# A change to a kernel

A Trainium2 kernel in Tile. Each change is traced through the code before it is run; then its result is given, and at the end why.

## The inputs

The reference program's inputs, by name, type and shape:

~~~text
x: float32 [8, 256, 512]
ctx_2048: float32 [8, 256, 512]
L0_xattn_Wq: float32 [512, 512]
L0_xattn_Wk: float32 [128, 512]
L0_xattn_Wv: float32 [128, 512]
L0_xattn_Wfc: float32 [512, 512]
L0_xattn_bfc: float32 [512]
L0_ffn_gate_weight: float32 [8, 512]
L0_ffn_gate_w: float32 [8, 352, 512]
L0_ffn_up_w: float32 [8, 352, 512]
L0_ffn_down_w: float32 [8, 512, 352]
L0_ffn_sh_gate_w: float32 [704, 512]
L0_ffn_sh_up_w: float32 [704, 512]
L0_ffn_sh_down_w: float32 [512, 704]
~~~

## The kernel

This version passes the check below.

~~~python
from contextlib import ExitStack
import concourse.bass as bass
import concourse.tile as tile
from concourse import mybir
from concourse.masks import make_identity
from concourse._compat import with_exitstack
F32 = mybir.dt.float32
I32 = mybir.dt.int32
ENG = mybir.EngineType
AF = mybir.ActivationFunctionType
ALU = mybir.AluOpType
AX = mybir.AxisListType
P = 128
B, S, D = 8, 256, 512
NT = B * S
NTT = NT // P
NC = D // P
QC = S // P
H, KVH, HD = 32, 8, 16
GH = H // KVH
NG = KVH // 4
KA = HD + 1
N_EXP, F = 8, 352
FS = 704
N_SH = FS // F
FCH = [(0, 128), (128, 128), (256, 96)]
TB = 512
NTB = NT // TB
TOP_K = 2
S_R = NT + P
N_TILE = TOP_K * NT // P - 1 + N_EXP
W = 528
W_ID = D + N_EXP
EPS = 1e-5
PSUM = bass.MemoryType.PSUM
PAUSE = 0.01, False
@with_exitstack
def xattn_ffn(
    ctx: ExitStack,
    tc: tile.TileContext,
    x: bass.AP,
    ctxT: bass.AP,
    wq: bass.AP,
    wkv: bass.AP,
    wfc: bass.AP,
    bfc: bass.AP,
    wgate: bass.AP,
    wsg: bass.AP,
    wsd: bass.AP,
    wgu: bass.AP,
    wd: bass.AP,
    out: bass.AP,
):
    nc = tc.nc
    ctx.enter_context(tc.manual_schedule(engines={ENG.PE, ENG.Activation, ENG.DVE, ENG.SP}))
    keep = ctx.enter_context(tc.tile_pool(name="keep", bufs=1))
    dram = ctx.enter_context(tc.tile_pool(name="dram", bufs=1, space=bass.MemoryType.DRAM))
    ps_m = ctx.enter_context(tc.tile_pool(name="ps_m", bufs=3, space=PSUM))
    right = ctx.enter_context(ExitStack())
    left = ctx.enter_context(ExitStack())
    ident = keep.tile([P, P], F32, name="ident")
    make_identity(nc, ident)
    t_exp = keep.tile([P, N_TILE], I32, name="t_exp")
    t_row = keep.tile([P, N_TILE], I32, name="t_row")
    t_one = keep.tile([P, N_TILE, N_EXP], F32, name="t_one")
    rows = dram.tile([N_EXP * S_R + P, W], F32, name="rows")
    feed = Shared(right, tc, ps_m, wsg, wsd, out)
    tail = attention(
        left, tc, ps_m, feed, x, ctxT, wq, wkv, wfc, bfc, wgate, out, ident,
        rows, t_exp, t_row, t_one,
    )
    left.close()
    routed(ctx, tc, ps_m, wgu, wd, ident, rows, t_exp, t_row, t_one, out, tail, right)
class Shared:
    TOTAL = (6 * 2 + 2 * 3) * 1.72
    def __init__(self, ph, tc, ps_m, wsg, wsd, out):
        self.nc, self.ps_m, self.wsg, self.wsd, self.out = tc.nc, ps_m, wsg, wsd, out
        wp = ph.enter_context(tc.tile_pool(name="wsh", bufs=1, side="right"))
        self.sums = ph.enter_context(tc.tile_pool(name="sums", bufs=2, side="right"))
        self.act = ph.enter_context(tc.tile_pool(name="act", bufs=1, side="right"))
        self.work = ph.enter_context(tc.tile_pool(name="sg", bufs=2, side="right"))
        self.gu = [
            [wp.tile([P, NC, F], F32, name=f"{n}{e}") for n in ("gate", "up")] for e in range(N_SH)
        ]
        self.down = [wp.tile([P, len(FCH), D], F32, name=f"wsd{e}") for e in range(N_SH)]
        self.hT, self.acc = {}, {}
    def load(self):
        nc = self.nc
        for e in range(N_SH):
            for k in range(2):
                nc.sync.dma_start(self.gu[e][k], self.wsg[e, :, k])
        for e in range(N_SH):
            nc.sync.dma_start(self.down[e], self.wsd[e])
    def pieces(self, b):
        nc, ps_m = self.nc, self.ps_m
        hT = self.hT.pop(b)
        act = self.act.tile([P, N_SH, len(FCH), S], F32, tag="act", name=f"act{b}")
        for e in range(N_SH):
            for fc, (f0, fn) in enumerate(FCH):
                ps = ps_m.tile([P, 2, S], F32, tag="m", name=f"gu{b}_{e}_{fc}")
                for i in range(2):
                    for c in range(NC):
                        nc.tensor.matmul(
                            ps[:fn, i],
                            lhsT=self.gu[e][i][:, c, f0 : f0 + fn],
                            rhs=hT[:, c],
                            start=(c == 0),
                            stop=(c == NC - 1),
                        )
                    if i == 0:
                        yield 1.72, True
                sg = self.work.tile([P, S], F32, tag="sg", name=f"sg{b}_{e}_{fc}")
                nc.scalar.activation(sg[:fn], ps[:fn, 0], AF.Tanh, scale=0.5)
                nc.vector.scalar_tensor_tensor(
                    sg[:fn], sg[:fn], 1.0, ps[:fn, 0], ALU.add, ALU.mult
                )
                nc.vector.scalar_tensor_tensor(
                    act[:fn, e, fc], sg[:fn], 0.5, ps[:fn, 1], ALU.mult, ALU.mult
                )
                yield 1.72, False
        acc = self.acc.pop(b)
        for q in range(QC):
            ps = ps_m.tile([P, D], F32, tag="m", name=f"o{b}_{q}")
            for e in range(N_SH):
                for fc, (_, fn) in enumerate(FCH):
                    nc.tensor.matmul(
                        ps,
                        lhsT=act[:fn, e, fc, q * P : (q + 1) * P],
                        rhs=self.down[e][:fn, fc],
                        start=(e == 0 and fc == 0),
                        stop=(e == N_SH - 1 and fc == len(FCH) - 1),
                    )
                    if (e, fc) in ((0, 1), (1, 0)):
                        yield 1.72, True
            nc.vector.tensor_add(acc[q], ps, acc[q])
            t0 = (b * QC + q) * P
            nc.sync.dma_start(self.out[t0 : t0 + P, :], acc[q])
            yield 1.72, False
class Filler:
    def __init__(self, *stages):
        self.stages = [[g, total, 0.0, ahead] for g, total, ahead in stages]
        self.credit = 0.0
        self.last, self.open = None, False
    def total(self):
        return sum(s[1] for s in self.stages)
    def step(self):
        s = self.last
        if not self.open:
            others = [t for t in self.stages if t is not self.last]
            s = min(others or self.stages, key=lambda t: t[2] / (t[1] * t[3]))
        piece = next(s[0], None)
        if piece is None:
            self.stages.remove(s)
            return
        cost, self.open = piece
        s[2] += cost
        self.credit -= cost
        self.last = s
    def fill(self, amount):
        self.credit += amount
        while self.stages and self.credit > 0:
            self.step()
    def drain(self):
        self.fill(1e9)
class Copies:
    def __init__(self, nc):
        self.by = {"ACT": nc.scalar.copy, "DVE": nc.vector.tensor_copy}
        self.free = "ACT"
    def __call__(self, dst, src):
        self.by[self.free](dst, src)
def routed(ctx, tc, ps_m, wgu, wd, ident, rows, t_exp, t_row, t_one, out, tail, right):
    nc = tc.nc
    weights = ctx.enter_context(tc.tile_pool(name="weights", bufs=1, reuse_waits="tile"))
    early = ctx.enter_context(tc.tile_pool(name="early", bufs=2, reuse_waits="tile"))
    ps_g = ctx.enter_context(tc.tile_pool(name="ps_g", bufs=2, space=PSUM, reuse_waits="tile"))
    ps_y = ctx.enter_context(tc.tile_pool(name="ps_y", bufs=1, space=PSUM, reuse_waits="tile"))
    wgu_all = weights.tile([P, N_EXP, NC, 2 * F], F32, name="wgu_all")
    wd_all = weights.tile([P, N_EXP, len(FCH), D], F32, name="wd_all")
    because = "worked out on the chip, at most N_EXP - 1 and N_EXP * S_R"
    def value(table, i, engine, top):
        return nc.values_load(
            table[0:1, i : i + 1],
            engines=(engine,),
            min_val=0,
            max_val=top,
            skip_runtime_bounds_check_because=because,
        )
    def up_weights(e):
        nc.sync.dma_start(wgu_all[:, e], wgu[e])
    def down_weights(e):
        nc.sync.dma_start(wd_all[:, e], wd[e])
    xs, xTs, acts, aTs, exps, w1s, ids = {}, {}, {}, {}, {}, {}, {}
    def load(i):
        first = value(t_row, i, ENG.SP, N_EXP * S_R)
        xs[i] = early.tile([P, W], F32, tag="xs", bufs=3, name=f"xs{i}")
        nc.sync.dma_start(xs[i], rows[bass.ds(first, P), :])
    def turn(i):
        row = xs.pop(i)
        ps = ps_m.tile([P, NC, P], F32, tag="m", name=f"rx{i}")
        for c in range(NC):
            nc.tensor.transpose(ps[:, c], row[:, c * P : (c + 1) * P], ident)
        xTs[i] = early.tile([P, NC, P], F32, tag="xT", name=f"rxT{i}")
        nc.scalar.copy(xTs[i], ps)
        wt = early.tile([P, N_EXP], F32, tag="wt", name=f"rw{i}")
        nc.vector.tensor_mul(wt, row[:, D : D + N_EXP], t_one[:, i])
        w1s[i] = early.tile([P, 1], F32, tag="w1", bufs=5, name=f"rw1_{i}")
        nc.vector.tensor_reduce(w1s[i], wt, AX.X, ALU.add)
        ids[i] = early.tile([P, 1], I32, tag="id", bufs=6, name=f"rid{i}")
        nc.vector.tensor_copy(ids[i], row[:, W_ID : W_ID + 1].bitcast(I32))
    def up(i):
        e = exps[i] = value(t_exp, i, ENG.PE, min(i, N_EXP - 1))
        seen = wgu_all[:, : min(i + 1, N_EXP)]
        gu = [ps_g.tile([P, F], F32, tag=f"g{k}", name=f"rg{i}_{k}") for k in range(2)]
        xT = xTs.pop(i)
        for k in range(2):
            for c in range(NC):
                w = seen[:, bass.ds(e, 1), c, k * F : (k + 1) * F]
                nc.tensor.matmul(
                    gu[k],
                    lhsT=xT[:, c],
                    rhs=w.rearrange("p o f -> p (o f)"),
                    start=(c == 0),
                    stop=(c == NC - 1),
                )
        sg = work.tile([P, F], F32, tag="sg", name=f"rsg{i}")
        nc.scalar.activation(sg, gu[0], AF.Silu)
        acts[i] = work.tile([P, F], F32, tag="act", name=f"ract{i}")
        nc.vector.tensor_mul(acts[i], gu[1], sg)
    def turn_act(i):
        a = acts.pop(i)
        ps = ps_m.tile([P, len(FCH), P], F32, tag="m", name=f"ra{i}")
        for fc, (f0, fn) in enumerate(FCH):
            nc.tensor.transpose(ps[:fn, fc], a[:, f0 : f0 + fn], ident)
        aT = aTs[i] = work.tile([P, len(FCH), P], F32, tag="aT", name=f"raT{i}")
        nc.vector.tensor_copy(aT[:, :2], ps[:, :2])
        nc.vector.tensor_copy(aT[: FCH[2][1], 2], ps[: FCH[2][1], 2])
    def down(i):
        e = exps.pop(i)
        seen = wd_all[:, : min(i + 1, N_EXP)]
        o = ps_y.tile([P, D], F32, tag="y", name=f"ro{i}")
        aT = aTs.pop(i)
        for fc, (_, fn) in enumerate(FCH):
            w = seen[:fn, bass.ds(e, 1), fc]
            nc.tensor.matmul(
                o,
                lhsT=aT[:fn, fc],
                rhs=w.rearrange("p o d -> p (o d)"),
                start=(fc == 0),
                stop=(fc == len(FCH) - 1),
            )
        y = work.tile([P, D], F32, tag="y", bufs=3, name=f"ry{i}")
        nc.vector.tensor_scalar(y, o, w1s.pop(i), None, ALU.mult)
        nc.gpsimd.indirect_dma_start(
            out=out,
            out_offset=bass.IndirectOffsetOnAxis(ap=ids.pop(i), axis=0),
            in_=y,
            in_offset=None,
            compute_op=ALU.add,
        )
    up_weights(0)
    up_weights(1)
    advance(tail, 3)
    load(0)
    load(1)
    down_weights(0)
    down_weights(1)
    up_weights(2)
    down_weights(2)
    advance(tail, 12)
    turn(0)
    for _ in tail:
        pass
    right.close()
    work = ctx.enter_context(
        tc.tile_pool(name="rwork", bufs=2, side="right", reuse_waits="tile")
    )
    for i in range(N_TILE + 2):
        if i + 2 < N_TILE:
            load(i + 2)
        if i + 3 < N_EXP:
            up_weights(i + 3)
            down_weights(i + 3)
        if i + 1 < N_TILE:
            turn(i + 1)
        if i < N_TILE:
            up(i)
        if 0 <= i - 2:
            down(i - 2)
        if 0 <= i - 1 < N_TILE:
            turn_act(i - 1)
def advance(stage, n):
    for _ in range(n):
        next(stage)
def attention(
    ph, tc, ps_m, feed, x, ctxT, wq, wkv, wfc, bfc, wgate, out, ident,
    rows, t_exp, t_row, t_one,
):
    nc = tc.nc
    cp = ph.enter_context(tc.tile_pool(name="aconst", bufs=1))
    p1 = ph.enter_context(tc.tile_pool(name="p1", bufs=1))
    p2 = ph.enter_context(tc.tile_pool(name="p2", bufs=2))
    p3 = ph.enter_context(tc.tile_pool(name="p3", bufs=3))
    small = ph.enter_context(tc.tile_pool(name="small", bufs=2))
    late = ph.enter_context(tc.tile_pool(name="late", bufs=1))
    ps_s = ph.enter_context(tc.tile_pool(name="ps_s", bufs=1, space=PSUM))
    ps_av = ph.enter_context(tc.tile_pool(name="ps_av", bufs=1, space=PSUM))
    nc.scalar.preload_act_table_set("exp_and_others")
    before = late.tile([P, P], F32, name="before")
    ones = late.tile([P, P], F32, name="ones")
    nc.gpsimd.memset(ones, 1.0)
    nc.gpsimd.affine_select(
        out=before,
        in_=ones,
        compare_op=ALU.is_gt,
        fill=0.0,
        base=0,
        pattern=[[1, P]],
        channel_multiplier=-1,
    )
    numbers = late.tile([P, N_EXP + NTT], I32, name="numbers")
    nc.gpsimd.iota(numbers[:, :N_EXP], pattern=[[S_R, N_EXP]], base=0, channel_multiplier=0)
    nc.gpsimd.iota(numbers[:, N_EXP:], pattern=[[P, NTT]], base=0, channel_multiplier=1)
    number_f = late.tile([P, 1], F32, name="number_f")
    nc.vector.tensor_copy(number_f, numbers[:, N_EXP : N_EXP + 1])
    first = late.tile([P, N_EXP], F32, name="first")
    nc.vector.tensor_copy(first, numbers[:, :N_EXP])
    count = late.tile([P, N_EXP], F32, name="count")
    nc.gpsimd.memset(count, 0.0)
    empty = late.tile([P, W], F32, name="empty")
    nc.gpsimd.memset(empty, 0.0)
    nc.gpsimd.iota(
        empty[:, W_ID : W_ID + 1].bitcast(I32), pattern=[[0, 1]], base=NT, channel_multiplier=1
    )
    mhalf = late.tile([P, QC], F32, name="mhalf")
    nc.gpsimd.memset(mhalf, -0.5)
    lower = late.tile([P, N_EXP, N_EXP], F32, name="lower")
    nc.gpsimd.memset(lower, 1.0)
    nc.gpsimd.affine_select(
        out=lower,
        in_=lower,
        compare_op=ALU.is_gt,
        fill=0.0,
        base=0,
        pattern=[[1, N_EXP], [-1, N_EXP]],
        channel_multiplier=0,
    )
    nm = [cp.tile([P, NG, GH, P], F32, name=f"nm{qc}") for qc in range(QC)]
    for t in nm:
        nc.gpsimd.memset(t, 0.0)
    vs = [cp.tile([P, QC, KVH, 32], F32, name=f"v{i}") for i in range(3)]
    for t in vs:
        nc.gpsimd.memset(t, 1.0)
    qtok = [cp.tile([P, NG * GH, 4, 32], F32, name=f"qtok{qc}") for qc in range(QC)]
    for t in qtok:
        nc.gpsimd.memset(t, 0.0)
    ktok = cp.tile([P, QC, KVH, 32], F32, name="ktok")
    nc.gpsimd.memset(ktok, 1.0)
    def load_tiles(pool, b, key):
        tiles = []
        for q in range(QC):
            t = pool.tile([P, D], F32, tag=f"{key}{q}", bufs=2, name=f"{key}{b}_{q}")
            nc.sync.dma_start(t, x[(b * QC + q) * P : (b * QC + q + 1) * P, :])
            tiles.append(t)
        return tiles
    def load_batch(b):
        xt = load_tiles(p2, b, "x")
        cT = p2.tile([P, NC, S], F32, tag="cT", name=f"cT{b}")
        nc.sync.dma_start(cT, ctxT[b])
        return xt, cT
    loaded = {0: load_batch(0)}
    wkv_sb = cp.tile([P, NC, 2 * KVH * HD], F32, name="wkv_sb")
    nc.sync.dma_start(wkv_sb, wkv)
    wq_sb = cp.tile([P, NC, D], F32, name="wq_sb")
    nc.sync.dma_start(wq_sb, wq)
    loaded[1] = load_batch(1)
    bfc_sb = cp.tile([P, D], F32, name="bfc_sb")
    nc.sync.dma_start(bfc_sb, bfc.partition_broadcast(P))
    wg_sb = cp.tile([P, NC, N_EXP], F32, name="wg_sb")
    nc.sync.dma_start(wg_sb, wgate)
    wfc_sb = cp.tile([P, NC, D], F32, name="wfc_sb")
    nc.sync.dma_start(wfc_sb, wfc)
    nc.sync.dma_start(out[NT:, :], empty[:, :D])
    nc.sync.dma_start(rows[N_EXP * S_R :, :], empty)
    def layernorm(tiles, b, key, width):
        mv = small.tile([P, QC, 2], F32, tag=f"mv{key}", name=f"mv{key}{b}")
        for q in range(QC):
            st = small.tile([P, 6], F32, tag="st", name=f"st{key}{b}_{q}")
            nc.vector.bn_stats(st, tiles[q])
            nc.vector.bn_aggr(mv[:, q], st)
        rstd = small.tile([P, QC], F32, tag=f"rstd{key}", name=f"rstd{key}{b}")
        nc.vector.tensor_scalar(rstd, mv[:, :, 1], EPS, None, ALU.add)
        nc.gpsimd.tensor_tensor(rstd, rstd, mhalf, ALU.pow)
        normed = []
        for q in range(QC):
            n = small.tile([P, width], F32, tag=f"row{key}", name=f"ln{key}{b}_{q}")
            nc.vector.tensor_scalar(
                n[:, :D], tiles[q], mv[:, q, 0:1], rstd[:, q : q + 1], ALU.subtract, ALU.mult
            )
            normed.append(n)
        return normed
    def transposed(row, dst, name):
        ps = ps_m.tile([P, NC, P], F32, tag="m", name=name)
        for c in range(NC):
            nc.tensor.transpose(ps[:, c], row[:, c * P : (c + 1) * P], ident)
        copy(dst, ps)
    copy = Copies(nc)
    qTs, kTs, os_ = {}, {}, {}
    def project(b):
        xt, cT = loaded.pop(b)
        normed = layernorm(xt, b, "a", D)
        v = vs[b % 3]
        ps = ps_m.tile([P, QC, 2, KVH, HD], F32, tag="m", name=f"pkv{b}")
        for kc in range(QC):
            for c in range(NC):
                nc.tensor.matmul(
                    ps[:, kc].rearrange("p o g d -> p (o g d)"),
                    lhsT=cT[:, c, kc * P : (kc + 1) * P],
                    rhs=wkv_sb[:, c],
                    start=(c == 0),
                    stop=(c == NC - 1),
                )
            if kc == 0:
                yield 1.72, True
        copy(ktok[:, :, :, 1:KA], ps[:, :, 0])
        copy(v[:, :, :, :HD], ps[:, :, 1])
        yield 1.72, False
        xT = p1.tile([P, NC, S], F32, tag="xT", name=f"xT{b}")
        for q in range(QC):
            transposed(normed[q], xT[:, :, q * P : (q + 1) * P], f"tx{b}_{q}")
            yield 0.44, False
        kT = p3.tile([P, NG, S], F32, tag="kT", name=f"kT{b}")
        kTs[b] = kT
        ps = ps_m.tile([P, NG, S], F32, tag="m", name=f"tk{b}")
        for G in range(NG):
            for kc in range(QC):
                nc.tensor.transpose(
                    ps[:, G, kc * P : (kc + 1) * P],
                    ktok[:, kc, 4 * G : 4 * G + 4].rearrange("p r d -> p (r d)"),
                    ident,
                )
        copy(kT, ps)
        yield 0.44, False
        for qc in range(QC):
            ps = ps_m.tile([P, NG * GH * 4, HD], F32, tag="m", name=f"pq{b}_{qc}")
            for c in range(NC):
                nc.tensor.matmul(
                    ps.rearrange("p h d -> p (h d)"),
                    lhsT=xT[:, c, qc * P : (qc + 1) * P],
                    rhs=wq_sb[:, c],
                    start=(c == 0),
                    stop=(c == NC - 1),
                )
                if c == 1:
                    yield 1.72, True
            to = qtok[qc].rearrange("p g r d -> p (g r) d")
            copy(to[:, :, 1:KA], ps)
            yield 1.72, False
        qT = p3.tile([P, NG, GH, S], F32, tag="qT", name=f"qT{b}")
        qTs[b] = qT
        for qc in range(QC):
            for G in range(NG):
                ps = ps_m.tile([P, GH, P], F32, tag="m", name=f"tq{b}_{qc}_{G}")
                for j in range(GH):
                    nc.tensor.transpose(
                        ps[:, j], qtok[qc][:, G * GH + j].rearrange("p r d -> p (r d)"), ident
                    )
                copy(qT[:, G, :, qc * P : (qc + 1) * P], ps)
                yield 0.44, False
    def maxima(b):
        qT, kT = qTs[b], kTs[b]
        def place(G, j0):
            ps = ps_m.tile([P, 2, S], F32, tag="m", name=f"tn{b}_{G}_{j0}")
            for j in range(2):
                for qc in range(QC):
                    nc.tensor.transpose(
                        ps[:, j, qc * P : (qc + 1) * P], nm[qc][:, G, j0 + j], ident
                    )
            nc.vector.tensor_add(qT[:, G, j0 : j0 + 2], ps, qT[:, G, j0 : j0 + 2])
        ready = []
        for G in range(NG):
            for j0 in range(0, GH, 2):
                for qc in range(QC):
                    ps = ps_s.tile([P, 4, 2, S], F32, tag="s", name=f"s1_{b}_{G}_{qc}_{j0}")
                    for j in range(2):
                        for r in range(4):
                            band = slice(32 * r, 32 * r + KA)
                            nc.tensor.matmul(
                                ps[:, r, j],
                                lhsT=qT[band, G, j0 + j, qc * P : (qc + 1) * P],
                                rhs=kT[band, G],
                                start=True,
                                stop=True,
                            )
                    to = nm[qc][:, G, j0 : j0 + 2].rearrange("p j (r x) -> p r j x", x=32)
                    nc.vector.tensor_reduce(to[:, :, :, 0], ps, AX.X, ALU.max, negate=True)
                    yield
                    if ready:
                        place(*ready.pop())
                    yield
                ready.append((G, j0))
        place(*ready.pop())
    def softmax(b):
        qT, kT, v = qTs.pop(b), kTs.pop(b), vs[b % 3]
        o = [p2.tile([P, D], F32, tag=f"o{qc}", bufs=1, name=f"o{b}_{qc}") for qc in range(QC)]
        os_[b] = o
        avs_ = {}
        def values(G, j0, kc, ex):
            if kc == 0:
                avs_[G, j0] = ps_av.tile([P, 2, S], F32, tag="av", name=f"av{b}_{G}_{j0}")
            av = avs_[G, j0]
            for r in range(4):
                nc.tensor.matmul(
                    av[32 * r : 32 * r + 32],
                    lhsT=v[:, kc, 4 * G + r],
                    rhs=ex[:, r],
                    start=(kc == 0),
                    stop=(kc == QC - 1),
                )
            if kc == QC - 1:
                sb = p2.tile([P, 2, S], F32, tag="avs", name=f"avs{b}_{G}_{j0}")
                nc.vector.tensor_copy(sb, av)
                return G, j0, sb
        def divide(G, j0, sb):
            ps = ps_m.tile([P, QC, 2, 4, 32], F32, tag="m", name=f"to{b}_{G}_{j0}")
            for qc in range(QC):
                for j in range(2):
                    nc.tensor.transpose(
                        ps[:, qc, j].rearrange("p r d -> p (r d)"),
                        sb[:, j, qc * P : (qc + 1) * P],
                        ident,
                    )
            rec = small.tile([P, QC, 2, 4, 1], F32, tag="rec", name=f"rec{b}_{G}_{j0}")
            nc.vector.reciprocal(rec, ps[:, :, :, :, HD : HD + 1])
            half = D // NG
            for qc in range(QC):
                to = o[qc][:, G * half : (G + 1) * half].rearrange(
                    "p (r j d) -> p j r d", r=4, j=GH
                )
                nc.vector.tensor_mul(
                    to[:, j0 : j0 + 2],
                    ps[:, qc, :, :, :HD],
                    rec[:, qc].to_broadcast([P, 2, 4, HD]),
                )
        behind, done = [], []
        for G in range(NG):
            for j0 in range(0, GH, 2):
                for kc in range(QC):
                    ps = ps_s.tile([P, 4, 2, S], F32, tag="s", name=f"s2_{b}_{G}_{kc}_{j0}")
                    for r in range(4):
                        band = slice(32 * r, 32 * r + KA)
                        nc.tensor.matmul(
                            ps[:, r],
                            lhsT=kT[band, G, kc * P : (kc + 1) * P],
                            rhs=qT[band, G, j0 : j0 + 2],
                            start=True,
                            stop=True,
                        )
                    ex = p2.tile([P, 4, 2, S], F32, tag="ex", name=f"ex{b}_{G}_{kc}_{j0}")
                    nc.scalar.activation(ex, ps, AF.Exp, scale=HD**-0.5)
                    yield
                    if done:
                        divide(*done.pop())
                    if behind:
                        done.append(values(*behind.pop()))
                        if done[-1] is None:
                            done.pop()
                    behind.append((G, j0, kc, ex))
                    yield
        last = values(*behind.pop())
        yield
        divide(*last)
    def close(b):
        acc = feed.acc[b] = load_tiles(feed.sums, b, "acc")
        for q in range(QC):
            nc.gpsimd.tensor_add(acc[q], acc[q], bfc_sb)
        o = os_.pop(b)
        for qc in range(QC):
            oT = p2.tile([P, NC, P], F32, tag="oT", bufs=1, name=f"oT{b}_{qc}")
            transposed(o[qc], oT, f"too{b}_{qc}")
            yield 0.44, False
            ps = ps_m.tile([P, D], F32, tag="m", name=f"fc{b}_{qc}")
            for c in range(NC):
                nc.tensor.matmul(
                    ps, lhsT=oT[:, c], rhs=wfc_sb[:, c], start=(c == 0), stop=(c == NC - 1)
                )
                if c == 1:
                    yield 1.72, True
            nc.vector.tensor_add(acc[qc], ps, acc[qc])
            yield 1.72, False
        n_rows = layernorm(acc, b, "f", W)
        hT = feed.hT[b] = feed.sums.tile([P, NC, S], F32, tag="hT", name=f"hT{b}")
        for qc, n in enumerate(n_rows):
            yield PAUSE
            yield PAUSE
            transposed(n, hT[:, :, qc * P : (qc + 1) * P], f"th{b}_{qc}")
        yield 0.9, False
        yield PAUSE
        yield from router(b, hT, n_rows)
    def ranks(s, n, name):
        shape = [P, QC, n, n]
        mine, other = s.unsqueeze(3).to_broadcast(shape), s.unsqueeze(2).to_broadcast(shape)
        gt = small.tile(shape, F32, tag=f"gt{n}", bufs=2, name=f"gt{name}")
        nc.vector.tensor_tensor(gt, other, mine, ALU.is_gt)
        eq = small.tile(shape, F32, tag=f"eq{n}", bufs=2, name=f"eq{name}")
        nc.vector.tensor_tensor(eq, other, mine, ALU.is_equal)
        nc.vector.tensor_mul(eq, eq, lower[:, :n, :n].unsqueeze(1).to_broadcast(shape))
        nc.vector.tensor_add(gt, gt, eq)
        rank = small.tile([P, QC, n], F32, tag=f"rank{n}", bufs=2, name=f"rank{name}")
        nc.vector.tensor_reduce(rank, gt, AX.X, ALU.add)
        return rank
    def router(b, hT, n_rows):
        ps = ps_m.tile([P, QC, N_EXP], F32, tag="m", name=f"lg{b}")
        for qc in range(QC):
            for c in range(NC):
                nc.tensor.matmul(
                    ps[:, qc],
                    lhsT=hT[:, c, qc * P : (qc + 1) * P],
                    rhs=wg_sb[:, c],
                    start=(c == 0),
                    stop=(c == NC - 1),
                )
        shape = [P, QC, N_EXP]
        top = small.tile([P, QC, 1], F32, tag="top", name=f"top{b}")
        nc.vector.tensor_reduce(top, ps, AX.X, ALU.max)
        s = small.tile(shape, F32, tag="score", name=f"score{b}")
        nc.vector.tensor_tensor(s, ps, top.to_broadcast(shape), ALU.subtract)
        nc.scalar.activation(s, s, AF.Exp)
        total = small.tile([P, QC, 1], F32, tag="total", name=f"total{b}")
        nc.vector.tensor_reduce(total, s, AX.X, ALU.add)
        nc.vector.reciprocal(total, total)
        nc.vector.tensor_mul(s, s, total.to_broadcast(shape))
        pairs = s.rearrange("p q (g e) -> p q g e", e=2)
        best = small.tile([P, QC, 4], F32, tag="best", name=f"best{b}")
        nc.vector.tensor_reduce(best, pairs, AX.X, ALU.max)
        gr = ranks(best, 4, f"g{b}")
        gm = small.tile([P, QC, 4], F32, tag="gm", name=f"gm{b}")
        nc.vector.tensor_scalar(gm, gr, 2.0, None, ALU.is_lt)
        nc.vector.tensor_mul(pairs, pairs, gm.unsqueeze(3).to_broadcast([P, QC, 4, 2]))
        er = ranks(s, N_EXP, f"e{b}")
        sel = small.tile(shape, F32, tag="sel", name=f"sel{b}")
        nc.vector.tensor_scalar(sel, er, float(TOP_K), None, ALU.is_lt)
        nc.vector.tensor_mul(s, s, sel)
        yield 1.0, False
        for _ in range(3):
            yield PAUSE
        pos = ps_m.tile([P, 2, QC, N_EXP], F32, tag="m", name=f"pos{b}")
        flat = sel.rearrange("p q e -> p (q e)")
        for k, m in enumerate((before, ones)):
            nc.tensor.matmul(
                pos[:, k].rearrange("p q e -> p (q e)"), lhsT=m, rhs=flat, start=True, stop=True
            )
        place = small.tile(shape, F32, tag="place", name=f"place{b}")
        for qc in range(QC):
            nc.vector.tensor_add(place[:, qc], count, first)
            nc.vector.tensor_add(place[:, qc], place[:, qc], pos[:, 0, qc])
            nc.vector.tensor_add(count, count, pos[:, 1, qc])
        for qc in range(QC):
            tt = b * QC + qc
            nc.vector.tensor_copy(n_rows[qc][:, D : D + N_EXP], s[:, qc])
            nc.gpsimd.tensor_copy(
                n_rows[qc][:, W_ID : W_ID + 1].bitcast(I32),
                numbers[:, N_EXP + tt : N_EXP + tt + 1],
            )
            nc.gpsimd.memset(n_rows[qc][:, W_ID + 1 :], 0.0)
        for k in range(TOP_K):
            mine = small.tile(shape, F32, tag="mine", name=f"mine{b}_{k}")
            nc.vector.scalar_tensor_tensor(mine, er, float(k), place, ALU.is_equal, ALU.mult)
            at = small.tile([P, QC, 1], F32, tag="at", name=f"at{b}_{k}")
            nc.vector.tensor_reduce(at, mine, AX.X, ALU.add)
            idx = small.tile([P, QC, 1], I32, tag="idx", bufs=4, name=f"idx{b}_{k}")
            nc.vector.tensor_copy(idx, at)
            for qc in range(QC):
                send(n_rows[qc], idx[:, qc])
    def send(row, idx):
        dma = nc.gpsimd.indirect_dma_start(
            out=rows,
            out_offset=bass.IndirectOffsetOnAxis(ap=idx, axis=0),
            in_=row,
            in_offset=None,
        ).ins
        tc.declare_no_dep(dma, group="rows", reason="no two of them write the same row")
        tc.add_to_no_dep_group("rows", dma)
    def plan():
        n16 = late.tile([P, NTT], F32, name="n16")
        nc.vector.tensor_copy(n16, numbers[:, N_EXP:])
        nc.vector.tensor_scalar(n16, n16, n16[:, 0:1], None, ALU.subtract)
        behind = late.tile([P, N_EXP], F32, name="behind")
        nc.vector.tensor_add(behind, count, first)
        nc.vector.tensor_scalar(behind, behind, number_f[:, 0:1], None, ALU.add)
        b_idx = late.tile([P, N_EXP, 1], I32, name="b_idx")
        nc.vector.tensor_copy(b_idx[:, :, 0], behind)
        for e in range(N_EXP):
            send(empty, b_idx[:, e])
        shape = [P, N_EXP, NTT]
        more = late.tile(shape, F32, name="more")
        nc.vector.tensor_tensor(
            more,
            count.unsqueeze(2).to_broadcast(shape),
            n16.unsqueeze(1).to_broadcast(shape),
            ALU.is_gt,
        )
        tiles = late.tile([P, N_EXP], F32, name="tiles")
        nc.vector.tensor_reduce(tiles, more, AX.X, ALU.add)
        nc.vector.tensor_scalar(tiles, tiles, 1.0, None, ALU.max)
        shape = [P, N_EXP, N_EXP]
        upto = late.tile(shape, F32, name="upto")
        nc.vector.tensor_mul(upto, lower, tiles.unsqueeze(1).to_broadcast(shape))
        start = late.tile([P, N_EXP], F32, name="start")
        nc.vector.tensor_reduce(start, upto, AX.X, ALU.add)
        end = late.tile([P, N_EXP], F32, name="end")
        nc.vector.tensor_add(end, start, tiles)
        nt_i = late.tile([P, N_TILE], I32, name="nt_i")
        nc.gpsimd.iota(nt_i, pattern=[[1, N_TILE]], base=0, channel_multiplier=0)
        n_t = late.tile([P, N_TILE], F32, name="n_t")
        nc.vector.tensor_copy(n_t, nt_i)
        shape = [P, N_TILE, N_EXP]
        mine = n_t.unsqueeze(2).to_broadcast(shape)
        here = late.tile(shape, F32, name="here")
        nc.vector.tensor_tensor(here, mine, end.unsqueeze(1).to_broadcast(shape), ALU.is_ge)
        e_t = late.tile([P, N_TILE], F32, name="e_t")
        nc.vector.tensor_reduce(e_t, here, AX.X, ALU.add)
        nc.vector.tensor_tensor(t_one, mine, start.unsqueeze(1).to_broadcast(shape), ALU.is_ge)
        nc.vector.tensor_sub(t_one, t_one, here)
        base = late.tile([P, N_EXP], F32, name="base")
        nc.vector.scalar_tensor_tensor(base, start, float(-P), first, ALU.mult, ALU.add)
        nc.vector.tensor_mul(here, t_one, base.unsqueeze(1).to_broadcast(shape))
        row = late.tile([P, N_TILE], F32, name="row")
        nc.vector.tensor_reduce(row, here, AX.X, ALU.add)
        nc.vector.scalar_tensor_tensor(row, n_t, float(P), row, ALU.mult, ALU.add)
        no = late.tile([P, N_TILE], F32, name="no")
        nc.vector.tensor_scalar(no, e_t, N_EXP - 0.5, None, ALU.is_gt)
        rest = late.tile([P, N_TILE], F32, name="rest")
        nc.vector.tensor_scalar(rest, row, -1.0, float(N_EXP * S_R), ALU.mult, ALU.add)
        nc.vector.tensor_mul(rest, rest, no)
        nc.vector.tensor_add(row, row, rest)
        nc.vector.tensor_copy(t_row, row)
        nc.vector.tensor_sub(e_t, e_t, no)
        nc.vector.tensor_copy(t_exp, e_t)
    PROJECT = 6 * 1.72 + 7 * 0.44
    CLOSE = 2 * (0.44 + 2 * 1.72) + 0.9 + 1.0 + 8 * PAUSE[0]
    for _ in project(0):
        pass
    loaded[2] = load_batch(2)
    other = Filler((project(1), PROJECT, 1.0))
    share = other.total() / 8
    for k, _ in enumerate(maxima(0)):
        if k % 2 == 0:
            other.fill(share)
    other.drain()
    feed.load()
    ends = None
    for b in range(B):
        if b + 3 < B:
            loaded[b + 3] = load_batch(b + 3)
        stages = []
        if b >= 2:
            stages.append((feed.pieces(b - 2), feed.TOTAL, 1.0))
        if b + 2 < B:
            stages.append((project(b + 2), PROJECT, 1.2))
        if b >= 1:
            stages.append((close(b - 1), CLOSE, 1.2))
        other = Filler(*stages)
        share = other.total() / 8
        scores, weights = maxima(b + 1) if b + 1 < B else None, softmax(b)
        for k in range(8):
            if scores:
                next(scores)
            if ends:
                next(ends, None)
                ends = None
            copy.free = "ACT"
            if scores:
                other.fill(0.6 * share)
            next(weights)
            next(weights)
            if scores:
                next(scores)
            copy.free = "DVE"
            other.fill(0.4 * share if scores else share)
        other.drain()
        if scores:
            next(scores, None)
        next(weights)
        ends = weights
    next(ends, None)
    copy.free = "ACT"
    last, rest = close(B - 1), feed.pieces(B - 2)
    more = False
    for _ in last:
        more = True
        while more:
            _, more = next(rest, (0, False))
    plan()
    for _ in rest:
        pass
    return feed.pieces(B - 1)
def kernel(**inputs):
    import numpy as np
    import concourse.bacc as bacc
    from concourse.bass_utils import run_bass_kernel_spmd
    a = {k: np.asarray(v) for k, v in inputs.items()}
    def chunked(w):
        return w.T.reshape(NC, P, -1).transpose(1, 0, 2)
    def up(w):
        return w.reshape(-1, F, D).transpose(0, 2, 1).reshape(-1, NC, P, F).transpose(0, 2, 1, 3)
    def down(w):
        t = np.zeros((w.shape[0], len(FCH) * P, D), w.dtype)
        t[:, :F] = w
        return t.reshape(-1, len(FCH), P, D).transpose(0, 2, 1, 3)
    arrays = {
        "x": a["x"].reshape(NT, D),
        "ctxT": a["ctx_2048"].transpose(0, 2, 1).reshape(B, NC, P, S).transpose(0, 2, 1, 3),
        "wq": chunked(a["L0_xattn_Wq"])
        .reshape(P, NC, NG, 4, GH, HD)
        .transpose(0, 1, 2, 4, 3, 5)
        .reshape(P, NC, D),
        "wkv": np.concatenate([chunked(a["L0_xattn_Wk"]), chunked(a["L0_xattn_Wv"])], axis=2),
        "wfc": chunked(a["L0_xattn_Wfc"]),
        "bfc": a["L0_xattn_bfc"],
        "wgate": chunked(a["L0_ffn_gate_weight"]),
        "wsg": np.stack([up(a["L0_ffn_sh_gate_w"]), up(a["L0_ffn_sh_up_w"])], axis=2),
        "wsd": down(a["L0_ffn_sh_down_w"].T.reshape(N_SH, F, D)),
        "wgu": np.concatenate([up(a["L0_ffn_gate_w"]), up(a["L0_ffn_up_w"])], axis=3),
        "wd": down(a["L0_ffn_down_w"].transpose(0, 2, 1)),
    }
    arrays = {k: np.ascontiguousarray(v) for k, v in arrays.items()}
    nc = bacc.Bacc("TRN2", target_bir_lowering=False, num_devices=1)
    args = [nc.dram_tensor(k, v.shape, F32, kind="ExternalInput").ap() for k, v in arrays.items()]
    args.append(nc.dram_tensor("y", (NT + P, D), F32, kind="ExternalOutput").ap())
    with tile.TileContext(nc) as tc:
        xattn_ffn(tc, *args)
    r = run_bass_kernel_spmd(nc, [arrays], core_ids=[0])
    return r.results[0]["y"][:NT].reshape(B, S, D)
~~~

## The check

Each version is built for the chip and then run in the instruction-level simulator with its race detector on. The run must end, and the outputs must be finite and agree with the reference within bounds. A version can fail by a data race, a semaphore race, a deadlock, NaN or inf, wrong values, a read of memory that it has not written, or a refusal by the build. The simulator fills memory that was never written with NaN and refuses most reads of bytes that still belong to an earlier tile. Tile gives a tile its slot at its first write; tiles of one tag take their slots in the order in which the code first writes them, while other ready work may be reordered; a deadlock over slots is found when the kernel is built. The race detector takes semaphore waits and drains, with what follows from them, as order. Queue order serves between TensorE's matmuls and transposes, except in the row-tile case below; on another engine it does not order a compute instruction's write after an earlier compute instruction's read, whatever the distance. It also counts as data races, when nothing orders them, two engines on one PSUM bank and 32-partition quadrant, reads included; two matmuls from different row tiles of one tiling mode into one bank and quadrant; and two Pool instructions in which different Q7 cores both read or both write the same 16 partitions, the cores being counted from each operand's start partition. A wait on an engine's compute instruction covers its earlier compute instructions. Most reads of SBUF or PSUM bytes last written under another tensor's name are refused, padding included.

## Change 1, to the kernel above

~~~diff
--- before.py
+++ after.py
@@ -404,7 +404,7 @@
             nc.tensor.transpose(ps[:, c], row[:, c * P : (c + 1) * P], ident)
         copy(dst, ps)
     copy = Copies(nc)
-    qTs, kTs, os_ = {}, {}, {}
+    qTs, kTs, os_, to_route = {}, {}, {}, {}
     def project(b):
         xt, cT = loaded.pop(b)
         normed = layernorm(xt, b, "a", D)
@@ -593,9 +593,8 @@
             yield PAUSE
             yield PAUSE
             transposed(n, hT[:, :, qc * P : (qc + 1) * P], f"th{b}_{qc}")
+        to_route[b] = hT, n_rows
         yield 0.9, False
-        yield PAUSE
-        yield from router(b, hT, n_rows)
     def ranks(s, n, name):
         shape = [P, QC, n, n]
         mine, other = s.unsqueeze(3).to_broadcast(shape), s.unsqueeze(2).to_broadcast(shape)
@@ -608,7 +607,8 @@
         rank = small.tile([P, QC, n], F32, tag=f"rank{n}", bufs=2, name=f"rank{name}")
         nc.vector.tensor_reduce(rank, gt, AX.X, ALU.add)
         return rank
-    def router(b, hT, n_rows):
+    def router(b):
+        hT, n_rows = to_route.pop(b)
         ps = ps_m.tile([P, QC, N_EXP], F32, tag="m", name=f"lg{b}")
         for qc in range(QC):
             for c in range(NC):
@@ -640,7 +640,7 @@
         sel = small.tile(shape, F32, tag="sel", name=f"sel{b}")
         nc.vector.tensor_scalar(sel, er, float(TOP_K), None, ALU.is_lt)
         nc.vector.tensor_mul(s, s, sel)
-        yield 1.0, False
+        yield 0.9, False
         for _ in range(3):
             yield PAUSE
         pos = ps_m.tile([P, 2, QC, N_EXP], F32, tag="m", name=f"pos{b}")
@@ -671,6 +671,7 @@
             nc.vector.tensor_copy(idx, at)
             for qc in range(QC):
                 send(n_rows[qc], idx[:, qc])
+        yield 0.9, False
     def send(row, idx):
         dma = nc.gpsimd.indirect_dma_start(
             out=rows,
@@ -737,7 +738,8 @@
         nc.vector.tensor_sub(e_t, e_t, no)
         nc.vector.tensor_copy(t_exp, e_t)
     PROJECT = 6 * 1.72 + 7 * 0.44
-    CLOSE = 2 * (0.44 + 2 * 1.72) + 0.9 + 1.0 + 8 * PAUSE[0]
+    CLOSE = 2 * (0.44 + 2 * 1.72) + 0.9 + 4 * PAUSE[0]
+    ROUTER = 2 * 0.9 + 3 * PAUSE[0]
     for _ in project(0):
         pass
     loaded[2] = load_batch(2)
@@ -755,6 +757,7 @@
         stages = []
         if b >= 2:
             stages.append((feed.pieces(b - 2), feed.TOTAL, 1.0))
+            stages.append((router(b - 2), ROUTER, 2.0))
         if b + 2 < B:
             stages.append((project(b + 2), PROJECT, 1.2))
         if b >= 1:
@@ -784,15 +787,16 @@
         ends = weights
     next(ends, None)
     copy.free = "ACT"
-    last, rest = close(B - 1), feed.pieces(B - 2)
-    more = False
-    for _ in last:
-        more = True
-        while more:
-            _, more = next(rest, (0, False))
+    before_last = router(B - 2)
+    other = Filler((before_last, ROUTER, 3.0), (feed.pieces(B - 2), feed.TOTAL, 1.0))
+    for _ in close(B - 1):
+        other.fill(1.72)
+    for _ in before_last:
+        pass
+    for _ in router(B - 1):
+        other.fill(1.72)
     plan()
-    for _ in rest:
-        pass
+    other.drain()
     return feed.pieces(B - 1)
 def kernel(**inputs):
     import numpy as np
~~~

### Trace

1. The hunks in order.
 - `to_route = {}` is a new Python dict that carries `hT, n_rows`.
 - `close(b)` stores `to_route[b]` and loses one PAUSE and the `yield from router`. Touched: tag `hT` in `sums` and tag `rowf` in `small`.
 - `router(b)` pops `to_route`. Its first cost changes from 1.0 to 0.9.
 - `router` gains a last `yield 0.9, False` after its `send` calls.
 - `CLOSE` becomes 2*3.88 + 0.9 + 0.04 = 8.70, and `ROUTER` = 1.83.
 - The main loop gains the stage `(router(b - 2), ROUTER, 2.0)` for b >= 2.
 - The tail runs `router(6)` and `pieces(6)` in a Filler beside `close(7)`, finishes `router(6)`, then runs `router(7)`, `plan()` and a drain.
 No tile, shape, tag or bufs count is altered.

2. Handover. `to_route[b]` is set in `close(b)`, which runs in block b+1 and is drained there. `router(b)` starts in block b+2, or in the tail for 6 and 7. `hT, n_rows = to_route.pop(b)` runs only at the generator's first `next`. The key exists for b = 0..5 in blocks 2..7 and for 6 and 7 in the tail. `feed.hT.pop(b)` acts on a separate dict. The handover closes.

3. Lifetime of `hT`. `sums` has bufs=2. In block b, `close(b-1)` creates `hT{b-1}` while `hT{b-2}` is read by both `pieces(b-2)` and `router(b-2)`. `hT{b-3}` had its last readers in block b-1, ended by `other.drain()`. Two live tiles fit two slots. The same holds for `acc`.

4. Lifetime of `rowf`. `layernorm` does `n = small.tile([P, width], F32, tag=f"row{key}", ...)` for q = 0 and 1, with no bufs override. The pool is `tc.tile_pool(name="small", bufs=2)`, so one batch fills both slots. The last uses of batch b's rows are in the fifth call of `router(b)`: `nc.vector.tensor_copy(n_rows[qc][:, D : D + N_EXP], s[:, qc])`, the Pool copy and memset, and `send(n_rows[qc], idx[:, qc])`. The first write of the next batch's rows is in the seventh call of `close(b+1)`, since six yields (0.44, 1.72, 1.72, twice) precede `n_rows = layernorm(acc, b, "f", W)`. Question: does router call 5 always precede close call 7 in the code's order? Before the change the router was the end of `close`, so it did.

5. Blocks 2 to 5, where a Filler step takes the smallest `t[2] / (t[1] * t[3])` other than the last stage. The divisors are pieces P 30.96, router R 3.66, project J 16.08, close C 10.44.
 - P 3.44 (.111), R .9 (.246), J 3.44 (.214), C .44 (.042), P (.222), C 3.88 (.372), J (.241), P (.333), J (.269), R (.2486), J (.296), R (.2514), J 8.20 (.510), R (.254), P (.444), then R's fifth call.
 - C stands at 3.88, after its third call, so its seventh is far off. The order holds here.

6. Blocks 6 and 7 have no project stage.
 - P .111, R .246, C .042, P .222, C .372, P .333, R .2486, P .444, R .2514, C 4.32 (.414), R .254, C 7.76 (.743), then R's fifth call.
 - C has made six calls at that point and its seventh comes afterwards. The margin is one step, but the order holds.

7. The tail: `other = Filler((before_last, ROUTER, 3.0), (feed.pieces(B - 2), feed.TOTAL, 1.0))`, with `other.fill(1.72)` after each yield of `close(7)`.
 - Fill 1: credit 1.72. Both ratios are 0, so `min` takes the first, router call 1, cost 0.9, credit 0.82. Then P with 1.72, open, credit -0.90.
 - Fill 2: credit 0.82. `self.open` forces P, credit -0.90.
 - Fill 3: credit 0.82. P is last, so router call 2 (PAUSE), credit 0.81. Then P open, credit -0.91.
 - Fill 4: credit 0.81. P closes, credit -0.91.
 - Fill 5: credit 0.81. Router call 3 (PAUSE), credit 0.80. Then P open, credit -0.92.
 - Fill 6: credit 0.80. P closes, credit -0.92.
 The `for _ in close(B - 1)` loop now makes close call 7. Router(6) has made three calls and yielded 0.9, PAUSE, PAUSE. Its fourth call only yields a PAUSE, and its fifth holds the writes and sends of the rows.

8. What close call 7 issues. `layernorm(acc, 7, "f", W)` first writes `lnf7_0` with `nc.vector.tensor_scalar(n[:, :D], tiles[q], ...)`. Both `rowf` slots belong to `lnf6_0` and `lnf6_1`. Their accessors still to come in the code are the DVE copy of the gates, the Pool copy and memset, and the four row sends of `router(6)`. A slot is released only after all accessors of its tile.

9. Could the scheduler move router(6)'s rest ahead? The kernel enters `tc.manual_schedule(engines={ENG.PE, ENG.Activation, ENG.DVE, ENG.SP})`, whose name and argument set the order of DVE by the code. The write of `lnf7_0` and the gate copy into `lnf6_0` are both on DVE, the write first. The write needs the slot, and the slot needs the copy that sits behind the write in the same queue. That is a cycle. The line meant to protect this, `for _ in before_last: pass`, comes after the whole `close(7)` loop, too late by the first `lnf7` write.

10. Could this be stale data instead of a block? The rows of batch 6 are not finished when the slot is asked for, and Tile does not give away a slot with accessors outstanding. The build looks for a free slot at the first write and finds none that can ever become free.

11. PSUM slots in the tail. `ps_m` has tag `m`, bufs=3. The open tiles are at most one `fc7_*` of close and one `gu6_*` or `o6_*` of pieces. `lg6` is written by PE and read by DVE within one router call, so the third slot keeps turning over. There is no second cycle from here.

12. Order of `count`. Routers run in rising b, each ended before the next begins: by the drain in blocks, and by `for _ in before_last` before `router(7)`. `plan()` follows `router(7)`, so it would read a finished `count`. The indices and the `rows` no-dependency group are as before.

13. Other tags in `small`. `score`, `sel` and `rank8` of router(6) stay live across its pauses, each with two slots, and router(7) starts later. `mvf` and `rstdf` are used only in `layernorm`. Only `rowf` has two tiles per batch against two slots with a lifetime that now crosses batches.

14. Weighing. Blocks 2 to 7 keep router call 5 ahead of close call 7. The tail does not: by arithmetic independent of any timing, three router calls precede the first write of `lnf7_0`, and five are needed. The fault is fixed by the code's order and is met when slots are allotted. The forecast is a deadlock over the two `rowf` slots, found when the kernel is built.

Verdict before the run: it deadlocks (chance of passing: 4 in 100).

### Result

The version deadlocked.

~~~text
DeadlockException: Deadlock detected!
Tile lnf1_0_1649 (needed by I-2028, InstTensorCopy from kernel.py::660) is waiting for a slot of tag 'rowf' of pool 'small' (bufs=2); all of that tag's slots are held by lnf0_0_1048, lnf0_1_1050.
Tile o2_1_1250 (needed by I-1435, InstTensorTensor from kernel.py::539) is waiting for a slot of tag 'o1' of pool 'p2' (bufs=1); all of that tag's slots are held by o1_1_824.
Tile too1_1_1500 (needed by I-1501, InstMatmult from kernel.py::404) is waiting for a slot of tag 'm' of pool 'ps_m' (bufs=3); all of that tag's slots are held by gu0_1_0_1415, pos0_1449, to2_0_0_1427.
If the tiles on a line above must be live at the same time, raise bufs= for their tag or give some of them another tag.
  line 834, in kernel: with tile.TileContext(nc) as tc:
~~~

## Trying a fix

In the message `o2_1` waits for `o1_1` (tag `o1`, `bufs=1`). `divide(0, 0)` of `softmax(2)` runs at k = 3 after 3.6 shares: 3.6 * 54.89 / 8 = 24.70. The new `router(b - 2)` stage keeps `close(1)` at three calls: the order reaches 23.33, then half of `gu0_1_0` passes the mark. `too1_1`, `close` call 4, therefore follows I-1435. Its `ps_m` slots are held by `to2_0_0`, `gu0_1_0` and `pos0`, whose DVE readers are I-1435 or queue behind it: a cycle. `lnf1_0` on `rowf` is a consequence, as the end of `router(0)` also waits. Step 7's tail fault remains real. A repair must put call 4 before that `divide`, and router call 5 before close call 7. Weights cost no memory, unlike more buffers; the tail needs its router loop moved.

~~~diff
--- before.py
+++ after.py
@@ -758,9 +758,9 @@
         if b >= 2:
             stages.append((feed.pieces(b - 2), feed.TOTAL, 1.0))
-            stages.append((router(b - 2), ROUTER, 2.0))
+            stages.append((router(b - 2), ROUTER, 6.0))
         if b + 2 < B:
             stages.append((project(b + 2), PROJECT, 1.2))
         if b >= 1:
-            stages.append((close(b - 1), CLOSE, 1.2))
+            stages.append((close(b - 1), CLOSE, 2.2))
         other = Filler(*stages)
         share = other.total() / 8
@@ -790,8 +790,9 @@
     before_last = router(B - 2)
     other = Filler((before_last, ROUTER, 3.0), (feed.pieces(B - 2), feed.TOTAL, 1.0))
-    for _ in close(B - 1):
+    for k, _ in enumerate(close(B - 1)):
         other.fill(1.72)
-    for _ in before_last:
-        pass
+        if k == 5:
+            for _ in before_last:
+                pass
     for _ in router(B - 1):
         other.fill(1.72)
~~~

With divisors 10.98 and 19.14, close call 4 starts at cost 15.13 in blocks 2 to 5, before 24.70, and at 11.69 in blocks 6 and 7, before 18.67 and 15.56. Router call 5 follows directly, ahead of close call 7. The tail ends `router(6)` after six yields. No tile or buffer is added. The remaining risk is another slot cycle from the changed interleaving; at most two `ps_m` tiles stay open across calls, so one slot still turns over as long as the readers of the tiles in it are not held up behind a blocked write. Chance of passing: 85 in 100.

The patched version passed the check.

The pass shows that with the new weights and the moved loop no wait is left unmet; the patched version was not run on a chip. It cures the fault through code order. "A repair must put call 4 before that `divide`" is too strong, as is the same "must" for router call 5: a second slot for each `o` tag would also break the reported cycle, and two more slots for `rowf` the one in the tail. Not every DVE reader of `to2_0_0` is I-1435 or behind it: the reciprocal and the first `tensor_mul` of that `divide` come before, and I-1435 is the last. The last two calls of `router(6)` lose their spread among the pieces. No run tested a hunk alone, so none is proven.

## Why change 1 failed

Tile frees a slot only after the last accessor of the tile in it. Here PE and DVE keep the code's order, so a write that needs the slot must not hold up, through any queue or PSUM tag, the reader that frees it.

In the passing kernel `CLOSE` was 9.74, so close's ratio was .332 against .333 for pieces. Its fourth call came at cost 18.52, within 24.35. The divisor 10.44 gives .372, so pieces go first there, and the router's turns let project step more often before close's fourth call.

On a chip. The build stops while the instructions are being ordered, so no program exists and nothing reaches a chip.

The trace in hindsight. The forecast named the right kind of failure, but by another cause. Steps 7 to 9 decided it, with a `rowf` cycle between `lnf7_0` and `lnf6_*` in the tail. The recount agrees: three calls of `router(6)` precede `close(7)`'s seventh. No run shows that cycle, because the build reports block 2 first; in the patched version `router(6)` ends before that seventh call.

Step 14 is false where it says "The forecast is a deadlock over the two `rowf` slots": the reported cycle runs through tag `o1` (one slot) and tag `m` (three slots), in block 2. Step 5 had the right sequence, but tested it only for `rowf`; tag `o` was not examined. The `rowf` line names `lnf1_0` and `lnf0_*`, so it does not confirm the tail finding.

To carry over. When a change alters the costs or stages of a filler that interleaves instruction streams, recount for every tag, whatever its number of slots, whether the last accessor of the tile that gives up a slot is still issued before the write that takes it, or can at least run without waiting for that write, and not only for the tiles the change names.
